# Two-layer model: time-mix, routed experts, masked attention, channel-mix with adapters

A Trainium2 kernel in Tile, and a series of changes to it. Each change is traced through the code, then its result is given.

The kernel keeps the activations of 2 × 1024 tokens in SBUF as `x`; `tmix_in` and `ffn1` work through them in four chunks of 512 tokens. In both each chunk first goes through an adapter, a generator of four steps that leaves its normalised result in columns 1 to 512 of a tile `q`; column 0 carries the last column of the preceding chunk, or zero where a sequence starts. `together` calls the generators of several chunks in the order of a string, so that the adapter of one chunk is traced between the steps of `mix`, `project` or `ffn` of earlier chunks. TensorE writes the products to PSUM tiles such as `ad` and `nv`, and VectorE, ScalarE and GpSimd finish them in SBUF. The framework derives the waits between engines from the accesses in code order, and each tag has a fixed number of slots that a later tile gets when the earlier one has been read for the last time.

## The kernel

This version passes the check below. Parts that the changes do not touch are left out, as marked.

~~~python
from contextlib import ExitStack
import concourse.bass as bass
import concourse.tile as tile
from concourse import mybir
from concourse.ap import dram_disjoint_views
from concourse.masks import make_identity
from concourse._compat import with_exitstack
F32 = mybir.dt.float32
I32 = mybir.dt.int32
U8 = mybir.dt.uint8
AF = mybir.ActivationFunctionType
ALU = mybir.AluOpType
AX = mybir.AxisListType
PSUM = bass.MemoryType.PSUM
DRAM = bass.MemoryType.DRAM
P = 128
B = 2
S = 1024
T = B * S
C = 256
CK = 512
NCK = T // CK
NBLK = T // P
E = 8
CAP = 512
NSLOT = E * CAP
NEAR = 256
BIG = 1.0e30
ROW = C + 16
VEC_W = dict(
# ... lines 31 to 33 left out
VEC_AT = {}
# ... lines 35 to 38 left out
NVEC = _at
def cols(widths):
    at, out = 0, {}
    for n, w in widths:
        out[n] = (at, at + w)
        at += w
    return out, at
WA, NWA = cols([("w1", 256), ("r", 512), ("k", 512), ("v", 512), ("o", 512), ("dw1", 256), ("w2", 256), ("dw2", 256)])
W1C, NW1C = cols([("q", 512), ("k", 512), ("v", 512), ("o", 512)])
W1A, NW1A = cols([("q", 2048), ("k", 2048), ("v", 2048), ("o", 2048)])
WF, NWF = cols([("r", 512), ("k", 512), ("v", 512), ("g", 16)])
D0, ND0 = cols([("wd", 256), ("wu", 256), ("bd", 1), ("bu", 2), ("g", 2), ("b", 2)])
D2, ND2 = cols([("w1", 256), ("w2", 256), ("b1", 1), ("b2", 2), ("g", 2), ("b", 2)])
def tiles(tc, **how):
    return tc.tile_pool(reuse_waits="tile", **how)
class Ctx:
    def vec(self, name, i=0, n=1):
        a, _ = VEC_AT[name]
        return self.vecs[:, a + i : a + i + n]
def staggered(items, *steps):
    for i in range(len(items) + len(steps) - 1):
        for j, step in enumerate(steps):
            if 0 <= i - j < len(items):
                step(items[i - j])
def part(t, table, name, c=None):
    a, b = table[name]
    v = t[:, a:b]
    return v if c is None else v.rearrange("p (c n) -> p c n", c=c)
def setup(k, ctx):
    nc, tc, ins = k.nc, k.tc, k.ins
    cp = ctx.enter_context(tiles(tc, name="const", bufs=1))
    k.vecs = cp.tile([P, NVEC], F32, name="vecs")
    nc.sync.dma_start(out=k.vecs, in_=ins["vecs"])
    k.ident = cp.tile([P, P], F32, name="ident")
    make_identity(nc, k.ident)
    k.avg = cp.tile([P, P], F32, name="avg")
    nc.vector.memset(k.avg, 1.0 / C)
    k.sel64 = cp.tile([P, 2], F32, name="sel64")
# ... lines 77 to 79 left out
    k.ones = cp.tile([P, P], F32, name="ones")
    nc.vector.memset(k.ones, 1.0)
    k.eps = {}
    for n, e in (("ln", 1e-5), ("gn", 0.00064)):
        k.eps[n] = cp.tile([P, 1], F32, name=f"eps_{n}")
        nc.vector.memset(k.eps[n], e)
def load_adapter0(k, pool):
    nc, ins = k.nc, k.ins
    k.d0 = []
    for b in range(B):
        i = nc.sync.value_load(ins["ids"][0:1, b : b + 1], min_val=0, max_val=7)
        t = pool.tile([P, ND0], F32, name=f"d0_{b}")
        nc.sync.dma_start(out=t, in_=ins["d0"][bass.ds(i, 1)].rearrange("o p f -> p (o f)"))
        k.d0.append(t)
def load_attn0(k, pool, raw):
    k.wa = pool.tile([P, NWA], F32, name="wa")
    k.nc.sync.dma_start(out=k.wa, in_=k.ins["wa"])
    lvl = raw.tile([P, 6, P // 4], U8, name="lvl")
    k.nc.sync.dma_start(out=lvl, in_=k.ins["lvl"])
    k.lvl = pool.tile([P, 6, 2 * S // P, P // 4], U8, name="lvls")
    k.nc.gpsimd.tensor_copy(k.lvl, lvl.unsqueeze(2).to_broadcast([P, 6, 2 * S // P, P // 4]))
def load_cond2_0(k, pool):
    nc, ins = k.nc, k.ins
    k.c2w1 = pool.tile([P, 2, 1024], F32, name="c2w1")
    nc.sync.dma_start(out=k.c2w1, in_=ins["c2w1"])
    k.c2w2, k.c2b2 = [], []
    for b in range(B):
        i = nc.sync.value_load(ins["ids"][0:1, 2 + b : 3 + b], min_val=0, max_val=7)
        w = pool.tile([P, 8, C], F32, name=f"c2w2_{b}")
        nc.sync.dma_start(out=w[:, :, 0:192], in_=ins["c2w2"])
        nc.sync.dma_start(out=w[:, :, 192:256], in_=ins["c2we"][bass.ds(i, 1)].rearrange("o p k f -> p (o k) f"))
        v = pool.tile([P, 2], F32, name=f"c2b2_{b}")
# ... lines 112 to 116 left out
def load_late(k, pool):
    nc, ins = k.nc, k.ins
    k.wf = pool.tile([P, NWF], F32, name="wf")
    nc.sync.dma_start(out=k.wf, in_=ins["wf"])
    k.d2 = []
    for b in range(B):
        i = nc.sync.value_load(ins["ids"][0:1, 4 + b : 5 + b], min_val=0, max_val=9)
        t = pool.tile([P, ND2], F32, name=f"d2_{b}")
        nc.sync.dma_start(out=t, in_=ins["d2"][bass.ds(i, 1)].rearrange("o p f -> p (o f)"))
        k.d2.append(t)
def centre_weights(k, sp, pp, packed, table, n_wu, n_bu):
    nc = k.nc
    for t in packed:
        wu, bu = (part(t, table, n) for n in (n_wu, n_bu))
        m = sp.tile([P, 2], F32, name="cwm")
# ... lines 132 to 134 left out
        pb = pp.tile([P, CK], F32, name="nv")
# ... lines 136 to 139 left out
def inverse_root(k, sp, var, eps):
    std = sp.tile(list(var.shape), F32, name="nstd")
    k.nc.scalar.activation(std, var, AF.Sqrt, bias=k.eps[eps])
    rs = sp.tile(list(var.shape), F32, name="nrs")
    k.nc.vector.reciprocal(rs, std)
    return rs
def adapter_steps(k, sp, pp, x, ch, dst, tables, names, hid):
    nc = k.nc
    packed, table = tables
    n_wd, n_wu, n_bd, n_bu = names
    b, t0 = ch // 2, ch * CK
    ts = slice(t0, t0 + CK)
    nb = CK // P
    wd = part(packed[b], table, n_wd, 2)
    wu, bd, bu, g, bb = (part(packed[b], table, n) for n in (n_wu, n_bd, n_bu, "g", "b"))
    both = sp.tile([P, CK], F32, name="both")
    nc.gpsimd.tensor_add(both, x[:, 0, ts], x[:, 1, ts])
    pz = pp.tile([P, CK], F32, name="ad", bufs=2)
    for c in range(2):
        nc.tensor.matmul(pz, lhsT=wd[:, c, :], rhs=x[:, c, ts], start=c == 0, stop=c == 1)
    z = sp.tile([P, CK], F32, name="z")
    nc.scalar.activation(z, pz, AF.Relu, bias=bd)
    pm = pp.tile([P, CK], F32, name="ad", bufs=2)
    nc.tensor.matmul(pm, lhsT=k.avg, rhs=both, start=True, stop=True)
    y = sp.tile([P, 2, CK], F32, name="y")
    for c in range(2):
        nc.vector.tensor_sub(y[:, c, :], x[:, c, ts], pm)
    yield
    py = [pp.tile([P, CK], F32, name="ad", bufs=2) for c in range(2)]
    for c in range(2):
        hs = slice(0, hid) if hid == P else slice(c * hid, (c + 1) * hid)
        nc.tensor.matmul(py[c], lhsT=wu[hs, c * P : (c + 1) * P], rhs=z[hs], start=True, stop=True)
    for c in range(2):
        nc.vector.scalar_tensor_tensor(y[:, c, :], py[c], bu[:, c : c + 1], y[:, c, :], ALU.add, ALU.add)
    sq = sp.tile([P, 2, CK], F32, name="nsq")
    nc.scalar.activation(sq, y, AF.Square)
    both = sp.tile([P, CK], F32, name="both")
    nc.gpsimd.tensor_add(both, sq[:, 0, :], sq[:, 1, :])
    yield
    pv = pp.tile([P, nb], F32, name="nv")
    for j in range(nb):
        nc.tensor.matmul(
            pv[:, j : j + 1], lhsT=both[:, j * P : (j + 1) * P], rhs=k.avg[:, 0:1], start=True, stop=True
        )
    rs = inverse_root(k, sp, pv, "ln")
    yield
    pb = pp.tile([P, CK], F32, name="ad", bufs=2)
    for j in range(nb):
        nc.tensor.matmul(
            pb[:, j * P : (j + 1) * P], lhsT=rs[:, j : j + 1].to_broadcast([P, P]), rhs=k.ident, start=True, stop=True
        )
    for c in range(2):
        t = sp.tile([P, CK], F32, name="t")
        nc.vector.scalar_tensor_tensor(t, y[:, c, :], g[:, c : c + 1], pb, ALU.mult, ALU.mult)
        nc.scalar.activation(dst[:, c, :], t, AF.Identity, bias=bb[:, c : c + 1])
    yield
def adapted(k, sp, pp, x, it, tables, names, hid):
    q = it["q"] = sp.tile([P, 2, CK + 1], F32, name="q", bufs=2)
    if it["ch"] % 2:
        k.nc.vector.tensor_copy(q[:, :, 0:1], it["prev"]["q"][:, :, CK : CK + 1])
    else:
        k.nc.vector.memset(q[:, :, 0:1], 0.0)
    yield from adapter_steps(k, sp, pp, x, it["ch"], q[:, :, 1:], tables, names, hid)
def together(order, **steps):
    for i in order:
        if i in steps:
            next(steps[i])
def tmix_in(k, x, r, kk, w, v):
    nc, tc = k.nc, k.tc
    wa = k.wa
    w1 = part(wa, WA, "w1", 2)
    W = {n: part(wa, WA, n, 2) for n in "rkv"}
# ... lines 212 to 218 left out
    ):
        centre_weights(k, sp, ap, k.d0, D0, "wu", "bu")
        def bank(i, shape=(P, CK)):
            return pp.tile(list(shape), F32, name=f"f{i}")
        def adapt(it):
            return adapted(k, sp, ap, x, it, (k.d0, D0), ("wd", "wu", "bd", "bu"), P)
        def mix(it):
            cur = it["q"][:, :, 1:]
            xx = sp.tile([P, 2, CK], F32, name="xx", bufs=2)
            nc.vector.tensor_sub(xx, it["q"][:, :, 0:CK], cur)
            xm = sp.tile([P, 2, CK], F32, name="xm")
            for c in range(2):
                nc.vector.scalar_tensor_tensor(
                    xm[:, c, :], xx[:, c, :], k.vec("maa_x", c), cur[:, c, :], ALU.mult, ALU.add
                )
            pm = ap.tile([P, CK], F32, name="pa")
            for c in range(2):
                nc.tensor.matmul(pm, lhsT=w1[:, c, :], rhs=xm[:, c, :], start=c == 0, stop=c == 1)
            m = sp.tile([P, CK], F32, name="m")
            nc.scalar.activation(m, pm, AF.Tanh)
            mixed = it["mixed"] = {n: sp.tile([P, 2, CK], F32, name=f"x{n}", bufs=2) for n in "wkvr"}
            yield
            for c in range(2):
                pf = [bank(f) for f in range(4)]
                for f in range(4):
                    fs = slice(f * 32, f * 32 + 32)
                    nc.tensor.matmul(pf[f], lhsT=w2[fs, c * P : (c + 1) * P], rhs=m[fs, :], start=True, stop=True)
                for f, n in enumerate("wkvr"):
                    t = mixed[n][:, c, :]
                    nc.vector.scalar_tensor_tensor(t, pf[f], k.vec(f"maa_{n}", c), xx[:, c, :], ALU.add, ALU.mult)
                    nc.gpsimd.tensor_add(t, t, cur[:, c, :])
                yield
        def project(it):
# ... lines 252 to 256 left out
            dd = sp.tile([P, CK], F32, name="dd")
# ... lines 258 to 272 left out
            for c in range(2):
                e = sp.tile([P, CK], F32, name="ew", bufs=2)
# ... lines 275 to 291 left out
        def centre_values():
            wv = part(wa, WA, "v").rearrange("p (g d) -> p g d", d=64)
            mean = sp.tile([P, 8], F32, name="wvm")
            nc.vector.reduce_sum(mean, wv, axis=AX.X)
            nc.vector.tensor_scalar_mul(mean, mean, 1.0 / 64)
            nc.vector.tensor_sub(wv, wv, mean.unsqueeze(2).to_broadcast([P, 8, 64]))
        its = [dict(ch=ch) for ch in range(NCK)]
        for i in range(NCK + 2):
            steps = {}
            if i == 1:
                centre_values()
            for n, at, step in (("a", i, adapt), ("m", i - 1, mix), ("p", i - 2, project)):
                if 0 <= at < NCK:
                    its[at]["prev"] = its[at - 1]
                    steps[n] = step(its[at])
            together("apmpapmppaamppp", **steps)
def wkv(k, r, kk, w, v, y, x):
    nc, tc = k.nc, k.tc
    NC = S // P
    M = NC - 1
    H = P // 2
# ... lines 313 to 316 left out
    ):
        eye = ap.tile([P, H], F32, name="eye")
        nc.vector.tensor_add(eye, k.ident[:, 0:H], k.ident[:, H:P])
        A = [ap.tile([P, 2, 2, NC, P], F32, name=f"A{b}") for b in range(B)]
# ... lines 321 to 323 left out
        def bank(pp, shape):
            return pp.tile(shape, F32, name="sc", bufs=4)
# ... lines 326 to 370 left out
        def decay(sp, b, l):
            h = 1 << l
            n = 2 * S // (2 * h)
            t2 = tot[b].rearrange("p (n two) -> p n two", two=2)
            kv = kk[b].rearrange("p c (n two h) -> p (c n) two h", two=2, h=h)
            rv = r[b].rearrange("p c (n two h) -> p (c n) two h", two=2, h=h)
            nc.gpsimd.tensor_mul(kv[:, :, 0, :], kv[:, :, 0, :], t2[:, :, 1].unsqueeze(2).to_broadcast([P, n, h]))
            nc.vector.tensor_mul(rv[:, :, 1, :], rv[:, :, 1, :], t2[:, :, 0].unsqueeze(2).to_broadcast([P, n, h]))
            nt = sp.tile([P, n], F32, name=f"tot{l}", bufs=2)
            nc.vector.tensor_mul(nt, t2[:, :, 0], t2[:, :, 1])
            tot[b] = nt
# ... lines 382 to 396 left out
        def states(sp, b):
            kt = sp.tile([P, NC, C], F32, name="kt", bufs=1)
            for n in range(0, M, 2):
                e = min(n + 2, M)
                pk = qp.tile([P, 2, C], F32, name="pk")
# ... lines 402 to 407 left out
            td = sp.tile([P, 2, H, M], F32, name="td")
# ... lines 409 to 413 left out
            pd = sp.tile([P, 2, H, M], F32, name="pd", bufs=1)
            for c in range(2):
                pu = qp.tile([P, NC, H], F32, name="pu")
# ... lines 417 to 427 left out
            st = sp.tile([P, 2, H, M], F32, name="st")
# ... lines 429 to 431 left out
        def output(sp, b, st, n):
            py = [qp.tile([P, 2, 2, 2, H], F32, name=f"py{half}") for half in range(2)]
            for c in range(2):
                for i in range(2):
                    ck = n + i
                    for par in range(2):
                        o = c * P + par * H
                        for half, hs in enumerate(halves):
# ... lines 440 to 446 left out
                            )
                    for own in range(2 if ck else 0):
                        for half, hs in enumerate(halves):
                            at = half if own == 0 else 1 - half
                            nc.tensor.matmul(
                                py[half][hs, c, i, own],
# ... lines 453 to 459 left out
            for a in range(2):
                t = sp.tile([P, 2, 2, H], F32, name="half")
                nc.scalar.copy(t, py[0][:, :, :, a])
                nc.vector.tensor_add(yv[:, :, :, a], t, py[1][:, :, :, 1 - a])
        with tiles(tc, name="wks", bufs=2) as sp, tiles(tc, name="wkp", bufs=1, space=PSUM) as pp:
            for b in range(B):
                ru = sp.tile([P, 2, S], F32, name="ru")
# ... lines 467 to 479 left out
        ):
            outs = [tmix_out(k, gs, gp, y, x, ch) for ch in range(NCK)]
            before = [states(sp, b) for b in range(B)]
            left = []
            for b in range(B):
                for n in range(0, NC, 2):
# ... lines 486 to 489 left out
                    if n % 4 == 2:
                        left.append(outs[(b * S + n * P) // CK])
            for steps in left:
                for _ in steps:
                    pass
def tmix_out(k, sp, pp, y, x, ch):
# ... lines 496 to 499 left out
    sq = sp.tile([P, 2, CK], F32, name="nsq")
    nc.scalar.activation(sq, y[:, :, ts], AF.Square)
    pv = pp.tile([P, nb * 4], F32, name="nv")
    for j in range(nb):
        for c in range(2):
            at = (j * 2 + c) * 2
            nc.tensor.matmul(pv[:, at : at + 2], lhsT=sq[:, c, j * P : (j + 1) * P], rhs=k.sel64, start=True, stop=True)
    rs = inverse_root(k, sp, pv, "gn")
    yield
    l = sp.tile([P, nb * 4, 64], F32, name="nl")
    nc.vector.tensor_copy(l, rs.unsqueeze(2).to_broadcast([P, nb * 4, 64]))
    yn = sp.tile([P, 2, CK], F32, name="yn", bufs=2)
    for c in range(2):
        pb = pp.tile([P, CK], F32, name="nb")
# ... lines 514 to 525 left out
    for c in range(2):
        po = pp.tile([P, CK], F32, name="pw", bufs=2)
# ... lines 528 to 532 left out
def cond2_0(k, x, o, choose, place):
# ... lines 534 to 538 left out
    ):
        end = len(C2CK) - 1
        for ch, (b0, nb) in enumerate(C2CK):
# ... lines 542 to 544 left out
            h = sp.tile([P, 8, CK], F32, name="h")
            for m in range(8):
                ph = pp.tile([P, CK], F32, name="ph")
# ... lines 548 to 554 left out
            for c in range(2):
                po = qp.tile([P, CK], F32, name="po")
# ... lines 557 to 569 left out
def to_tokens(k, pp, src, blk, name):
    nc = k.nc
    pt = pp.tile([P, C], F32, name=name)
    for c in range(2):
        nc.tensor.transpose(pt[:, c * P : (c + 1) * P], src[:, c, blk * P : (blk + 1) * P], k.ident)
    return pt
class Route:
    def __init__(self, k, c2, xs, rp, rt, pp, qp):
# ... lines 578 to 581 left out
        self.ct = rt.tile([P, NBLK, ROW], F32, name="ct")
        self.L = rt.tile([P, NBLK, E], F32, name="L")
        self.top = rt.tile([P, NBLK], F32, name="top")
        self.oh = [rt.tile([P, n, 2, E], F32, name=f"oh{ch}") for ch, (_, n) in enumerate(C2CK)]
        self.cum = rt.tile([P, NBLK, E], F32, name="cum")
        self.at = rt.tile([P, NBLK, 2], F32, name="at")
        self.kept = rt.tile([P, NBLK, 2], F32, name="kept")
        self.si = rt.tile([P, NBLK, 2], I32, name="si")
        self.run = rt.tile([P, 1, 2, E], F32, name="run", bufs=2)
        nc.vector.memset(self.run, 0.0)
        self.tri = tri = rt.tile([P, P], F32, name="tri")
# ... lines 593 to 596 left out
        def iota(name, shape, pattern, base, channel):
            t = rt.tile(shape, F32, name=name)
            nc.gpsimd.iota(
                t, pattern=pattern, base=base, channel_multiplier=channel, allow_small_or_imprecise_dtypes=True
            )
            return t
# ... lines 603 to 611 left out
    def choose(self, ch):
# ... lines 613 to 618 left out
        pl = self.pp.tile([P, CK // P, E], F32, name="pl")[:, 0:nb]
# ... lines 620 to 625 left out
        L = left = self.L[:, bs]
# ... lines 627 to 629 left out
        for kk in range(2):
            if kk == 0:
                mx = self.top[:, bs]
            else:
                mx = self.rt.tile([P, CK // P], F32, name="mx", bufs=2)[:, 0:nb]
            nc.vector.reduce_max(mx, left, axis=AX.X)
            cand = self.rt.tile([P, CK // P, E], F32, name="cand", bufs=2)[:, 0:nb]
            nc.vector.tensor_tensor(cand, left, mx.unsqueeze(2).to_broadcast(N3), ALU.is_equal)
            nc.vector.scalar_tensor_tensor(cand, cand, -16.0, self.ie[:, 0:nb], ALU.mult, ALU.add)
            first = self.rt.tile([P, CK // P], F32, name="first", bufs=2)[:, 0:nb]
# ... lines 640 to 642 left out
            if kk == 0:
                left = self.rt.tile([P, CK // P, E], F32, name="left", bufs=2)[:, 0:nb]
                nc.vector.scalar_tensor_tensor(left, o, -BIG, L, ALU.mult, ALU.add)
    def place(self, ch):
# ... lines 647 to 652 left out
        cum = self.pp.tile(N4, F32, name="pc")[:, 0:nb]
# ... lines 654 to 661 left out
        keep = self.rt.tile(N4, F32, name="keep", bufs=2)[:, 0:nb]
        nc.vector.scalar_tensor_tensor(keep, cum, float(CAP), oh, ALU.is_le, ALU.mult)
        slot = self.rt.tile(N4, F32, name="slots", bufs=2)[:, 0:nb]
# ... lines 665 to 670 left out
        q = self.rt.tile([P, CK // P, 2], F32, name="q", bufs=2)[:, 0:nb]
# ... lines 672 to 682 left out
        run = self.rt.tile([P, 1, 2, E], F32, name="run", bufs=2)
# ... lines 684 to 686 left out
    def finish(self):
# ... lines 688 to 690 left out
        pc = self.pp.tile([P, CK // P, 2, E], F32, name="pc")
        nc.tensor.matmul(pc[:, 0, 0], lhsT=k.ones, rhs=self.run[:, 0, 0], start=True, stop=True)
        c1 = rt.tile([P, E], F32, name="c1")
        nc.vector.tensor_copy(c1, pc[:, 0, 0])
        k.more = rp.tile([P, E, CAP // P], F32, name="more")
# ... lines 696 to 701 left out
        k.cw = rp.tile([P, 2, NBLK], F32, name="cw")
        def bc(t):
            return t.unsqueeze(2).to_broadcast(N3)
        def tile3(name):
            return rt.tile(N3, F32, name=name)
        def tile2(name):
            return rt.tile([P, NBLK], F32, name=name)
# ... lines 709 to 739 left out
def load_counts(k, pool):
    nc, ins = k.nc, k.ins
    k.idx = pool.tile([P, 8, 32], F32, name="idx")
    with tiles(k.tc, name="ldc", bufs=1) as lp:
        ii = lp.tile([P, 8, 32], I32, name="ii")
        nc.sync.dma_start(out=ii, in_=ins["idx"].rearrange("(q p) j -> p q j", p=P))
        mm = lp.tile([P, 8, 32], U8, name="mm")
        nc.sync.dma_start(out=mm, in_=ins["idxm"].rearrange("(q p) j -> p q j", p=P))
        mf = lp.tile([P, 8, 32], F32, name="mf")
# ... lines 749 to 752 left out
    k.lc = pool.tile([P, 8, NEAR], F32, name="lc")
    k.iok = pool.tile([P, S], F32, name="iok")
    nc.gpsimd.iota(k.iok, pattern=[[1, S]], base=0, channel_multiplier=0, allow_small_or_imprecise_dtypes=True)
def count_keys(k, sp, n, qb):
    nc = k.nc
    key = k.iok[:, 0 : n.shape[-1]]
    nc.vector.tensor_scalar(n, key, k.idx[:, qb, 0:1], None, ALU.is_equal)
    for j in range(1, 32):
        nc.vector.scalar_tensor_tensor(n, key, k.idx[:, qb, j : j + 1], n, ALU.is_equal, ALU.add)
    none = sp.tile([P, n.shape[-1]], F32, name="none")
    nc.vector.tensor_scalar(none, n, 0.0, -BIG, ALU.is_equal, ALU.mult)
    nc.vector.tensor_scalar_max(n, n, 1.0)
    nc.scalar.activation(n, n, AF.Ln)
    nc.vector.tensor_add(n, n, none)
def load_expert(k, wp, e):
    nc, ins = k.nc, k.ins
    w1 = wp.tile([P, 2, 1024], F32, name="w1")
    nc.sync.dma_start(out=w1, in_=ins["mw1"][e])
    w2 = wp.tile([P, 8, C], F32, name="w2")
    nc.sync.dma_start(out=w2, in_=ins["mw2"][e])
    return w1, w2
def moe(k, xs, ys, wp, loaded):
# ... lines 775 to 779 left out
    ):
        b2 = cp.tile([P, E * C], F32, name="b2")
        nc.sync.dma_start(out=b2, in_=ins["mb2"].to_broadcast([P, E * C]))
        rows = dram_disjoint_views(ys[:], E * 4)
        own = cp.tile([P, E, 4], F32, name="own")
# ... lines 785 to 787 left out
        for e in range(E):
            w1, w2 = loaded[e]
            xe, more = (sp.tile([P, 4, ROW], F32, name=n) for n in ("xe", "more"))
# ... lines 791 to 797 left out
            empty = sp.tile([P, 4], F32, name="empty")
            nc.vector.scalar_tensor_tensor(empty, no, 0.0, own[:, e], ALU.is_equal, ALU.mult)
            to = sp.tile([P, 4], F32, name="to")
            nc.vector.scalar_tensor_tensor(to, k.more[:, e], float(T), no, ALU.mult, ALU.add)
            row = sp.tile([P, 4], I32, name="row")
            nc.vector.scalar_tensor_tensor(row, to, -1.0, empty, ALU.add, ALU.add)
            xt = sp.tile([P, 2, CAP], F32, name="xt")
            for c in range(2):
                pt = pp.tile([P, CAP], F32, name="pt")
# ... lines 807 to 809 left out
            h = sp.tile([P, 8, CAP], F32, name="h")
            for m in range(8):
                ph = pp.tile([P, CAP], F32, name="ph")
# ... lines 813 to 817 left out
            ye = sp.tile([P, 4, C], F32, name="ye")
            for j in range(4):
                po = pp.tile([P, C], F32, name="po")
# ... lines 821 to 834 left out
def combine(k, x, ys):
    nc, tc = k.nc, k.tc
    with tiles(tc, name="mog", bufs=2) as gp, tiles(tc, name="moq", bufs=2, space=PSUM) as pp:
        for b4 in range(NCK):
            po = [pp.tile([P, CK], F32, name=f"po{c}") for c in range(2)]
            g = [gp.tile([P, 4, C], F32, name=f"g{kk}", bufs=4) for kk in range(2)]
# ... lines 841 to 843 left out
            for j in range(4):
                blk = b4 * 4 + j
                o = gp.tile([P, C], F32, name="o", bufs=4)
# ... lines 847 to 853 left out
def load_cond1(k, pool):
    nc, ins = k.nc, k.ins
    k.w1c = pool.tile([P, NW1C], F32, name="w1c")
    k.bk = pool.tile([P, 4], F32, name="bk")
# ... lines 858 to 863 left out
    u = pool.tile([P, B], F32, name="up")
    nc.sync.dma_start(out=u, in_=ins["up"].to_broadcast([P, B]))
    lam = pool.tile([P, B], F32, name="lam")
    nc.scalar.activation(lam, u, AF.Exp, scale=-5.0)
    nc.vector.tensor_scalar_mul(lam, lam, 10.0)
    k.sel = pool.tile([P, B], F32, name="sel")
    nc.vector.tensor_scalar(k.sel, lam, 1.0, None, ALU.is_ge)
    k.coef = pool.tile([P, B], F32, name="coef")
# ... lines 872 to 874 left out
    k.far = pool.tile([1, B + 1], I32, name="isfar")
def find_far(k, sp, pp):
    nc = k.nc
    far = sp.tile([P, B + 1], F32, name="far")
    nc.vector.reduce_max(far[:, 2:3], k.idx.rearrange("p q j -> p (q j)"), axis=AX.X)
    nc.vector.tensor_scalar(far[:, 2:3], far[:, 2:3], float(NEAR), None, ALU.is_ge)
    nc.vector.tensor_scalar(far[:, 0:2], k.sel, 1.0, None, ALU.is_lt)
    nc.vector.tensor_scalar_add(far[:, 0:2], far[:, 0:2], far[:, 2:3])
    nc.vector.tensor_add(far[:, 2:3], far[:, 0:1], far[:, 1:2])
    pf = pp.tile([1, B + 1], F32, name="pv")
    nc.tensor.matmul(pf, lhsT=k.ones[:, 0:1], rhs=far, start=True, stop=True)
    nc.vector.tensor_copy(k.far, pf)
def cond1_project(k, x, b, pp, qT, kT, v, keys):
# ... lines 888 to 891 left out
    for t0 in range(0, S, CK):
        for m in range(2):
            for dst, w, end in ((qT, wq, S), (kT, wk, keys)):
# ... lines 895 to 897 left out
                pq = pp.tile([P, CK], F32, name="pq")
# ... lines 899 to 907 left out
                if dst is qT:
                    nc.vector.tensor_scalar(dst[:, m, ls], pq[:, 0:n], k.vec("bq", m), 0.25, ALU.add, ALU.mult)
                else:
                    for par in range(2):
                        g = 2 * m + par
# ... lines 913 to 915 left out
    for j in range(0, keys // P, 2):
        pv = pp.tile([P, 2, C], F32, name="pv")
# ... lines 918 to 927 left out
def cond1_divide(k, sp, bank, aU, aT, qs):
    nc = k.nc
    a = sp.tile([P, 16, 16], F32, name="a")
    def divide():
        pa = bank([P, 4, P])
        for g in range(4):
            nc.tensor.transpose(pa[:, g, :], aU[g], k.ident)
        p4 = pa.rearrange("p g (r d) -> p (g r) d", d=32)
        rd = sp.tile([P, 16], F32, name="rd")
        nc.vector.reciprocal(rd, p4[:, :, 16])
        nc.vector.tensor_mul(a, p4[:, :, 0:16], rd.unsqueeze(2).to_broadcast([P, 16, 16]))
    def back():
        pb = bank([P, 4, P])
        a2 = a.rearrange("p h d -> p (h d)")
        for c in range(2):
            nc.tensor.transpose(pb[:, c, :], a2[:, c * P : (c + 1) * P], k.ident)
        for c in range(2):
            nc.vector.tensor_scalar_add(aT[:, c, qs], pb[:, c, :], k.vec("bv", c))
    return [divide, back]
def cond1_output(k, b, o, aT, bank, halves=(0, 1)):
    nc = k.nc
    wo = part(k.w1c, W1C, "o", 2)
    def step(half, c):
        ts = slice(b * S + half * CK, b * S + (half + 1) * CK)
        ls = slice(half * CK, (half + 1) * CK)
        po = bank([P, CK])
        for i in range(2):
            nc.tensor.matmul(po, lhsT=wo[:, i, c * P : (c + 1) * P], rhs=aT[:, i, ls], start=i == 0, stop=i == 1)
        nc.scalar.activation(o[:, c, ts], po, AF.Identity, bias=k.vec("bo", c))
    return [lambda half=half, c=c: step(half, c) for half in halves for c in range(2)]
def cond1_near(k, x, o, ys):
    nc, tc = k.nc, k.tc
    nkb = NEAR // P
    with tiles(tc, name="l1r", bufs=2) as rp:
        its = []
        with tiles(tc, name="l1a", bufs=2, space=PSUM) as pp:
            combine(k, x, ys)
            find_far(k, rp, pp)
            for b in range(B):
                qT = rp.tile([P, 2, S], F32, name="qT")
                kT = rp.tile([P, 4, NEAR], F32, name="kT")
                v = rp.tile([P, nkb, 16, 32], F32, name="v")
                aT = rp.tile([P, 2, S], F32, name="aT")
                cond1_project(k, x, b, pp, qT, kT, v, NEAR)
                its += [dict(at=(b, q0, g), qT=qT, kT=kT, v=v, aT=aT) for q0 in range(0, 8, 2) for g in range(4)]
        with (
            tiles(tc, name="l1s", bufs=2) as sp,
            tiles(tc, name="l1p", bufs=1, space=PSUM) as pp,
        ):
            def scores(it):
                b, q0, g = it["at"]
                it["ps"] = [pp.tile([P, 2, NEAR], F32, name=f"ps{i}") for i in range(4)]
# ... lines 980 to 990 left out
            def weights(it, half):
                b, q0, g = it["at"]
                for i in (2 * half, 2 * half + 1):
                    pe = sp.tile([P, 2, NEAR], F32, name="pe", bufs=10)
                    for j in range(2):
                        nm = sp.tile([P, 1], F32, name="nm", bufs=4)
# ... lines 997 to 1008 left out
            def turn(it, half):
                ptps = []
                for i in (2 * half, 2 * half + 1):
                    ptp = pp.tile([P, nkb, 2, P], F32, name="ptp", bufs=2)
                    for j in range(2):
                        for kb in range(nkb):
                            nc.tensor.transpose(ptp[:, kb, j, :], it["pe"][i][:, j, kb * P : (kb + 1) * P], k.ident)
                    ptps.append(ptp)
                for copy, ptp in zip((nc.vector.tensor_copy, nc.scalar.copy), ptps):
                    pt = sp.tile([P, nkb, 2, P], F32, name="pt", bufs=8)
                    copy(pt, ptp)
                    it.setdefault("pt", []).append(pt)
# ... lines 1021 to 1023 left out
            def bank(shape):
                spare.append(spare.pop(0))
                return pp.tile(shape, F32, name=spare[-1])
            def values(it):
                b, q0, g = it["at"]
                for _ in range(2 if len(later) > 4 else 1):
                    if later:
                        later.pop(0)()
                if g == 0:
                    state["aU"] = sp.tile([P, 4, 2, P], F32, name="aU")
                aU = state["aU"]
                po = pp.tile([P, 2, P], F32, name="po")
# ... lines 1036 to 1050 left out
                if q0 % 4 == 2:
                    later.extend(cond1_output(k, b, o, it["aT"], bank, [q0 // 4]))
            for i in range(len(its) + 2):
                it, ahead = (its[j] if 0 <= j < len(its) else None for j in (i, i - 1))
                if it:
                    scores(it)
# ... lines 1057 to 1059 left out
                if i >= 2:
                    values(its[i - 2])
                if it:
                    weights(it, 1)
                    turn(it, 0)
            spare += [f"ps{i}" for i in range(4)]
            if len(later) > 4:
                later[-5], later[-4] = later[-4], later[-5]
            for step in later:
                step()
def cond1_any(k, x, o, b):
    tc = k.tc
    with tiles(tc, name="l1r", bufs=1) as rp:
        qT = rp.tile([P, 2, S], F32, name="qT")
        kT = rp.tile([P, 4, S], F32, name="kT")
        v = rp.tile([P, 8, 16, 32], F32, name="v")
        aT = rp.tile([P, 2, S], F32, name="aT")
# ... lines 1077 to 1084 left out
        with tiles(tc, name="l1o", bufs=4, space=PSUM) as pp:
            for step in cond1_output(k, b, o, aT, lambda shape: pp.tile(shape, F32, name="po")):
                step()
def cond1_heads(k, b, qT, kT, v, aT, sp, pp, tp):
    nc, ins = k.nc, k.ins
    state = {}
    def scores(it):
        qb, h0 = it["at"]
        if h0 == 0:
            mk8 = sp.tile([P, S], U8, name="mk8")
            nc.sync.dma_start(out=mk8, in_=ins["mask"][qb * P : (qb + 1) * P, :])
            mk = sp.tile([P, S], F32, name="mk", bufs=1)
            nc.vector.tensor_scalar_add(mk, mk8, -1.0)
            t = state["bias", qb] = sp.tile([P, S], F32, name="bias")
# ... lines 1099 to 1101 left out
        ps = [pp.tile([P, S], F32, name=f"ps{i}", bufs=1) for i in range(2)]
# ... lines 1103 to 1114 left out
        for i in range(2):
            pe = sp.tile([P, S], F32, name="pe", bufs=4)
            nm = sp.tile([P, 1], F32, name="nm")
# ... lines 1118 to 1129 left out
    def turn(it):
        it["pt"] = []
        for pe in it["pe"]:
            pt = sp.tile([P, 8, P], F32, name="pt", bufs=4)
            for half in range(2):
                ptp = pp.tile([P, 4, P], F32, name="ptp")
# ... lines 1136 to 1138 left out
                if half == 0:
                    nc.vector.tensor_copy(pt[:, 0:4], ptp)
                else:
                    nc.scalar.copy(pt[:, 4:8], ptp)
            it["pt"].append(pt)
    def values(it):
        qb, h0 = it["at"]
        if h0 == 0:
            state["aU"] = sp.tile([P, 4, P], F32, name="aU")
        if h0 % 4 == 0:
            state["po"] = tp.tile([P, P], F32, name="po")
# ... lines 1150 to 1162 left out
        if h0 == 14:
            bank = lambda shape: tp.tile(shape, F32, name="pa")
            for step in cond1_divide(k, sp, bank, [aU[:, g, :] for g in range(4)], aT, slice(qb * P, (qb + 1) * P)):
                step()
    staggered([dict(at=(qb, h)) for qb in range(8) for h in range(0, 16, 2)], scores, turn, values)
def load_attn1(k, pool, names):
    for n in names:
        k.w1a[n] = pool.tile([P, 2048], F32, name=f"w1a{n}")
        k.nc.sync.dma_start(out=k.w1a[n], in_=part(k.ins["w1a"], W1A, n))
def attn1(k, ci, x):
    nc, tc = k.nc, k.tc
    wk, wv = (k.w1a[n].rearrange("p (c n) -> p c n", c=2) for n in "kv")
    NB = S // P
    G = S // 16
    with tiles(tc, name="a1r", bufs=1) as rp, tiles(tc, name="a1s", bufs=2) as sp:
        tri = rp.tile([P, 2, P], F32, name="tri")
        nc.gpsimd.memset(tri, 1.0)
        wbs = rp.tile([P, 4, G + 2 * P + G], F32, name="wbs")
# ... lines 1181 to 1202 left out
        near = rp.tile([P, 2, P], U8, name="near")
        for i, t in enumerate((wbs[:, 3, left], wbs[:, 0, right])):
            nc.vector.tensor_scalar(near[:, i], t, 0.0, None, ALU.is_ge)
        for b in range(B):
            kT = rp.tile([P, 8, S], F32, name="kT")
            v = rp.tile([P, NB, 1024], F32, name="v")
            g = rp.tile([P, 2, 2, G], F32, name="g")
            sk = rp.tile([P, 8, G], F32, name="sk")
            sv = rp.tile([P, 8, 2, 64], F32, name="sv")
# ... lines 1212 to 1217 left out
            with tiles(tc, name="a1a", bufs=3, space=PSUM) as pp:
                for m in range(8):
                    ms = slice(m * P, (m + 1) * P)
                    for half in range(2):
                        ts = slice(b * S + half * CK, b * S + (half + 1) * CK)
                        ls = slice(half * CK, (half + 1) * CK)
                        pq = pp.tile([P, CK], F32, name="pq")
# ... lines 1225 to 1227 left out
                    pg = pp.tile([P, G], F32, name="pg", bufs=2)
# ... lines 1229 to 1231 left out
                for half in range(2):
                    hs = slice(half * CK, (half + 1) * CK)
                    for j in range(NB):
                        pv = pp.tile([P, CK], F32, name="pv")
# ... lines 1236 to 1240 left out
                        if j % 2:
                            nc.scalar.copy(v[:, j, hs], pv)
                        else:
                            nc.vector.tensor_copy(v[:, j, hs], pv)
                    pv = pp.tile([P, CK], F32, name="pv")
# ... lines 1246 to 1260 left out
def attn1_heads(k, b, x, ci, kT, v, sk, sv, masks, rp, sp, pp, yp):
# ... lines 1262 to 1265 left out
    NB = S // P
    G = S // 16
    rows = {}
    W = 2 * P + G
    def inner(n):
        return 0 < n < NB - 1
    def queries(n):
        qT = rp.tile([P, 8, 2 * P], F32, name="qT", bufs=2)
        for m in range(0, 8, 4):
            pq = pp.tile([P, 4, 2 * P], F32, name="ps")
# ... lines 1276 to 1286 left out
    def scores(it):
# ... lines 1288 to 1292 left out
        k0 = max(0, n - 1) * P
        nk = 3 * P if inner(n) else 2 * P
        hps = [slice(64 * i, 64 * i + 64) for i in range(2)]
        keys = (slice(3 * P - nk, 3 * P), slice(G, G + nk))
# ... lines 1297 to 1299 left out
        for pair in range(2):
            ps = pp.tile([P, 2, CK], F32, name="ps")
            pe = sp.tile([P, 2, W], F32, name="pe", bufs=4)
            den = sp.tile([P, 2], F32, name="den", bufs=4)
            nm = sp.tile([P, 2], F32, name="nm", bufs=4)
# ... lines 1305 to 1314 left out
            for i in range(2):
                nc.vector.tensor_tensor_reduce(
                    out=pe[:, i],
                    in0=ps[:, i, used[i]],
                    in1=wbs[:, 0 if n == 0 else 3 if n == NB - 1 else 1 + i, (1 - i) * G : (1 - i) * G + W],
                    scale=-1.0,
                    scalar=0.0,
# ... lines 1322 to 1328 left out
            extra = sp.tile([P, 2], F32, name="extra", bufs=3)
            nc.scalar.activation(extra, nm, AF.Exp)
            rd = sp.tile([P, 2], F32, name="rd", bufs=3)
# ... lines 1332 to 1336 left out
    def turn(it):
        n, m = it["at"]
        pt = [yp.tile([P, 4, P], F32, name=f"pt{j}") for j in range(2)]
        pts = yp.tile([P, 2, P], F32, name="pts")
        for pair in range(2):
            pe = it["pe"][pair].rearrange("p i w -> p (i w)")
            for i in range(2):
                for j in range(2):
                    at = i * 3 * P + j * P
                    nc.tensor.transpose(pt[1 - j if i and inner(n) else j][:, 2 * pair + i, :], pe[:, at : at + P], k.ident)
            nc.tensor.transpose(pts[:, pair, :], pe[:, 2 * P : 3 * P], k.ident)
        ptt = it["pt"] = sp.tile([P, 3, 4, P], F32, name="ptt")
        its = it["pts"] = sp.tile([P, 2, P], F32, name="ptts")
        nc.scalar.copy(ptt[:, 0], pt[0])
        if inner(n):
            for i in range(2):
                nc.vector.tensor_mul(ptt[:, 1 + i], pt[1], tri[:, i : i + 1, :].to_broadcast([P, 4, P]))
        else:
            nc.vector.tensor_copy(ptt[:, 1], pt[1])
        nc.scalar.copy(its, pts)
    def values(it):
        n, m = it["at"]
        k0 = max(0, n - 1)
        if inner(n):
            blocks = [(0, v[:, n]), (1, v[:, n - 1]), (2, v[:, n + 1])]
        else:
            blocks = [(0, v[:, k0]), (1, v[:, k0 + 1])]
        blocks.append((3, sv.rearrange("p m i d -> p (m i d)")))
        if m % 4 == 0:
            rows["py"] = yp.tile([P, 4, P], F32, name="py")
        py = rows["py"]
        for pair in range(2):
            for j, keys in blocks:
                for i in range(2):
                    hs = slice((2 * (m + pair) + i) * 64, (2 * (m + pair) + i) * 64 + 64)
                    nc.tensor.matmul(
                        py[64 * i : 64 * i + 64, (m + pair) % 4, :],
                        lhsT=keys[:, hs],
                        rhs=it["pts"][:, pair, :] if j == 3 else it["pt"][:, j, 2 * pair + i, :],
                        start=j == 0,
                        stop=j == 3,
                    )
        m += 1
        if m % 4 == 3:
            if n % 2 == 0 and m == 3:
                rows["yT"] = rp.tile([P, 8, 2 * P], F32, name="yT")
# ... lines 1383 to 1386 left out
    def output(n):
        yT = rows["yT"]
        ts = slice(b * S + (n - 1) * P, b * S + (n + 1) * P)
        po = pp.tile([P, 2, CK], F32, name="ps")
        for c in range(2):
            for m in range(8):
                nc.tensor.matmul(
                    po[:, c, 0 : 2 * P], lhsT=wo[:, m, c * P : (c + 1) * P], rhs=yT[:, m, :], start=m == 0, stop=m == 7
                )
        nc.vector.tensor_add(x[:, :, ts], x[:, :, ts], po[:, :, 0 : 2 * P])
# ... lines 1397 to 1400 left out
def ffn1(k, x, out):
# ... lines 1402 to 1407 left out
    ):
        centre_weights(k, sp, ap, k.d2, D2, "w2", "b2")
        def adapt(it):
            return adapted(k, sp, ap, x, it, (k.d2, D2), ("w1", "w2", "b1", "b2"), 64)
        def ffn(it):
            ch = it["ch"]
            cur, prev = it["q"][:, :, 1:], it["q"][:, :, 0:CK]
            df = sp.tile([P, 2, CK], F32, name="df")
            nc.vector.tensor_sub(df, cur, prev)
            mix = {n: sp.tile([P, 2, CK], F32, name=f"x{n}") for n in "rk"}
            def mixed(n):
                for c in range(2):
                    nc.vector.scalar_tensor_tensor(
                        mix[n][:, c, :], df[:, c, :], k.vec(f"mu{n}", c), prev[:, c, :], ALU.mult, ALU.add
                    )
            def tokens(l, w, j0):
                t = pp.tile([P, 2, C], F32, name="f")
                for j in range(2):
                    js = slice((j0 + j) * P, (j0 + j + 1) * P)
                    for i in range(2):
                        nc.tensor.matmul(t[:, j, :], lhsT=l[:, i, js], rhs=w[:, i, :], start=i == 0, stop=i == 1)
                return t
            mixed("k")
            ka = sp.tile([P, 2, CK], F32, name="ka")
            for c in range(2):
                pk = pp.tile([P, CK], F32, name="f")
                for i in range(2):
                    nc.tensor.matmul(
                        pk, lhsT=wk[:, i, c * P : (c + 1) * P], rhs=mix["k"][:, i, :], start=i == 0, stop=i == 1
                    )
                nc.scalar.activation(ka[:, c, :], pk, AF.Relu)
            nc.gpsimd.tensor_mul(ka, ka, ka)
            yield
            mixed("r")
            o = sp.tile([P, 4, C], F32, name="o")
            for j in range(0, 4, 2):
                nc.scalar.activation(o[:, j : j + 2, :], tokens(mix["r"], wr, j), AF.Sigmoid)
                yield
            for j in range(0, 4, 2):
                px = pp.tile([P, 2, C], F32, name="f")
                for jj in range(2):
                    t0 = (ch * 4 + j + jj) * P
                    for c in range(2):
                        nc.tensor.transpose(px[:, jj, c * P : (c + 1) * P], x[:, c, t0 : t0 + P], k.ident)
                yield
                oj = o[:, j : j + 2, :]
                nc.vector.tensor_mul(oj, oj, tokens(ka, wv, j))
                nc.vector.tensor_add(oj, oj, px)
                t0 = (ch * 4 + j) * P
                nc.sync.dma_start(out=out[t0 : t0 + 2 * P, :].rearrange("(j p) f -> p j f", p=P), in_=oj)
                yield
        its = [dict(ch=ch) for ch in range(NCK)]
        for i in range(NCK + 1):
            steps = {}
            for n, at, step in (("a", i, adapt), ("f", i - 1, ffn)):
                if 0 <= at < NCK:
                    its[at]["prev"] = its[at - 1]
                    steps[n] = step(its[at])
            together("afaffaffaff", **steps)
@with_exitstack
def program(ctx: ExitStack, tc: tile.TileContext, ins, out):
    k = Ctx()
    k.nc, k.tc, k.ins = tc.nc, tc, ins
    nc = tc.nc
    dp = ctx.enter_context(tc.tile_pool(name="dram", bufs=1, space=DRAM))
    xs = dp.tile([2 * NSLOT + 2 * T, ROW], F32, name="xs")
    ys = dp.tile([3 * T + NSLOT, C], F32, name="ys")
    xp = ctx.enter_context(tiles(tc, name="xres", bufs=1))
    x = xp.tile([P, 2, T], F32, name="x")
    xv = ins["xT"].rearrange("(c p) t -> p c t", p=P)
    setup(k, ctx)
    for ch in range(NCK):
        ts = slice(ch * CK, (ch + 1) * CK)
        nc.scalar.dma_start(out=x[:, :, ts], in_=xv[:, :, ts])
    lp = ctx.enter_context(tiles(tc, name="late", bufs=1))
    with tiles(tc, name="w0", bufs=1) as wp:
        load_adapter0(k, wp)
        with tiles(tc, name="rkwv", bufs=1) as ap:
            r, kk, w = ([ap.tile([P, 2, S], F32, name=f"{n}{b}") for b in range(B)] for n in "rkw")
            v = ap.tile([P, NBLK, C], F32, name="v")
            with tiles(tc, name="zero", bufs=1) as zp:
                load_attn0(k, wp, zp)
                load_late(k, lp)
                z = zp.tile([P, ROW], F32, name="z")
# ... lines 1492 to 1500 left out
            with tiles(tc, name="y0", bufs=1) as yp:
                y = yp.tile([P, 2, T], F32, name="y")
                wkv(k, r, kk, w, v, y, x)
    k.w1a = {}
    with tiles(tc, name="c", bufs=1) as cp, tiles(tc, name="w3k", bufs=1, side="right") as kp:
        c2 = cp.tile([P, 2, T], F32, name="c2")
# ... lines 1507 to 1538 left out
    def pm(w):
        c = w.shape[0] // P
        return w.reshape(c, P, -1).transpose(1, 0, 2).reshape(P, -1)
    def pv(v):
        return v.reshape(-1, P).T
    def twice(w, axis):
        return np.concatenate([w, w], axis)
    def quads(w):
        w = w.reshape(2, 4, 2, 16, *w.shape[1:])
        return w.swapaxes(1, 2).reshape(256, *w.shape[4:])
# ... lines 1549 to 1584 left out
    def pack(parts, table):
        return np.concatenate([parts[n] for n in table], -1)
# ... lines 1587 to 1607 left out
def kernel(**inputs):
# ... lines 1609 to 1612 left out
    ins = {
        n[3:]: nc.dram_tensor(n, v.shape, mybir.dt.from_np(v.dtype), kind="ExternalInput").ap()
        for n, v in arrays.items()
    }
    out = nc.dram_tensor("out_x", (T, C), F32, kind="ExternalOutput").ap()
# ... lines 1618 to 1622 left out
~~~

## The check

Each version is built for the chip and then run in the instruction-level simulator with its race detector on. The run must end, and the outputs must be finite and agree with the reference within bounds. A version can fail by a data race (a PSUM bank conflict among them), a semaphore race, a deadlock, NaN or inf, wrong values, a read of memory that it has not written, or a refusal by the build. The simulator fills memory that was never written with NaN and refuses most reads of bytes that still belong to an earlier tile. Tile gives a tile its slot at its first write; tiles of one tag take their slots in the order in which the code first writes them, while other ready work may be reordered; a deadlock over slots is found when the kernel is built.

## Change 1, to the kernel above

~~~diff
--- before.py
+++ after.py
@@ -161,7 +161,7 @@
     nc.scalar.activation(z, pz, AF.Relu, bias=bd)
     pm = pp.tile([P, CK], F32, name="ad", bufs=2)
     nc.tensor.matmul(pm, lhsT=k.avg, rhs=both, start=True, stop=True)
-    y = sp.tile([P, 2, CK], F32, name="y")
+    y = sp.tile([P, 2, CK], F32, name="y", bufs=2)
     for c in range(2):
         nc.vector.tensor_sub(y[:, c, :], x[:, c, ts], pm)
     yield
@@ -171,7 +171,7 @@
         nc.tensor.matmul(py[c], lhsT=wu[hs, c * P : (c + 1) * P], rhs=z[hs], start=True, stop=True)
     for c in range(2):
         nc.vector.scalar_tensor_tensor(y[:, c, :], py[c], bu[:, c : c + 1], y[:, c, :], ALU.add, ALU.add)
-    sq = sp.tile([P, 2, CK], F32, name="nsq")
+    sq = sp.tile([P, 2, CK], F32, name="nsq", bufs=2)
     nc.scalar.activation(sq, y, AF.Square)
     both = sp.tile([P, CK], F32, name="both")
     nc.gpsimd.tensor_add(both, sq[:, 0, :], sq[:, 1, :])
@@ -194,7 +194,7 @@
         nc.scalar.activation(dst[:, c, :], t, AF.Identity, bias=bb[:, c : c + 1])
     yield
 def adapted(k, sp, pp, x, it, tables, names, hid):
-    q = it["q"] = sp.tile([P, 2, CK + 1], F32, name="q", bufs=2)
+    q = it["q"] = sp.tile([P, 2, CK + 1], F32, name="q", bufs=3)
     if it["ch"] % 2:
         k.nc.vector.tensor_copy(q[:, :, 0:1], it["prev"]["q"][:, :, CK : CK + 1])
     else:
@@ -296,15 +296,17 @@
             nc.vector.tensor_scalar_mul(mean, mean, 1.0 / 64)
             nc.vector.tensor_sub(wv, wv, mean.unsqueeze(2).to_broadcast([P, 8, 64]))
         its = [dict(ch=ch) for ch in range(NCK)]
-        for i in range(NCK + 2):
+        for i in range(NCK):
+            its[i]["prev"] = its[i - 1]
+        together("aabababb", a=adapt(its[0]), b=adapt(its[1]))
+        for i in range(NCK + 1):
             steps = {}
-            if i == 1:
+            if i == 0:
                 centre_values()
-            for n, at, step in (("a", i, adapt), ("m", i - 1, mix), ("p", i - 2, project)):
+            for n, at, step in (("a", i + 2, adapt), ("m", i, mix), ("p", i - 1, project)):
                 if 0 <= at < NCK:
-                    its[at]["prev"] = its[at - 1]
                     steps[n] = step(its[at])
-            together("apmpapmppaamppp", **steps)
+            together("apmpapmpapamppp", **steps)
 def wkv(k, r, kk, w, v, y, x):
     nc, tc = k.nc, k.tc
     NC = S // P
~~~

The change runs the adapters of `tmix_in` two chunks ahead of `mix`, interleaves the first two in a prologue, and gives `y`, `nsq` and `q` more slots. Two things are to be checked: whether column `CK` of each even chunk's `q` is written before the next chunk's `adapted` copies it, and whether three slots of `q` cover every chunk still to be read.

The string `"aabababb"` runs a1 a2 b1 a3 b2 a4 b3 b4, where a is `adapt(its[0])` and b is `adapt(its[1])`. Column `CK` of chunk 0's `q` is the last column of `dst`, which is written only in the fourth step, a4, by `nc.scalar.activation(dst[:, c, :], t, AF.Identity, bias=bb[:, c : c + 1])`. Chunk 1 is odd, so b1 issues `k.nc.vector.tensor_copy(q[:, :, 0:1], it["prev"]["q"][:, :, CK : CK + 1])`. That is the third step of eight, and a4 is the sixth.

When the copy is traced, the memset of column 0 is the one write chunk 0's `q` has had. Waits follow code order, so the copy has no write of column `CK` to wait for, and a4's write is ordered behind it.

Three slots hold chunks 0, 1 and 2. Chunk 3 takes chunk 0's slot in trip 1, after the three `m` steps of `mix(its[0])` in trip 0, and its own copy follows all four steps of chunk 2. The slots suffice; the prologue's copy reads a column never written.

Verdict: it reads memory that it has not written, or goes out of bounds.

Result: the version read memory that it had not written, or went out of bounds.

~~~text
RuntimeError: Attempt to read data for sbuf tensor q_201 (id: 32) accessed memory that's uninitialized
~~~

## Change 2, to the kernel above

~~~diff
--- before.py
+++ after.py
@@ -161,7 +161,7 @@
     nc.scalar.activation(z, pz, AF.Relu, bias=bd)
     pm = pp.tile([P, CK], F32, name="ad", bufs=2)
     nc.tensor.matmul(pm, lhsT=k.avg, rhs=both, start=True, stop=True)
-    y = sp.tile([P, 2, CK], F32, name="y")
+    y = sp.tile([P, 2, CK], F32, name="y", bufs=2)
     for c in range(2):
         nc.vector.tensor_sub(y[:, c, :], x[:, c, ts], pm)
     yield
@@ -171,7 +171,7 @@
         nc.tensor.matmul(py[c], lhsT=wu[hs, c * P : (c + 1) * P], rhs=z[hs], start=True, stop=True)
     for c in range(2):
         nc.vector.scalar_tensor_tensor(y[:, c, :], py[c], bu[:, c : c + 1], y[:, c, :], ALU.add, ALU.add)
-    sq = sp.tile([P, 2, CK], F32, name="nsq")
+    sq = sp.tile([P, 2, CK], F32, name="nsq", bufs=2)
     nc.scalar.activation(sq, y, AF.Square)
     both = sp.tile([P, CK], F32, name="both")
     nc.gpsimd.tensor_add(both, sq[:, 0, :], sq[:, 1, :])
@@ -194,12 +194,13 @@
         nc.scalar.activation(dst[:, c, :], t, AF.Identity, bias=bb[:, c : c + 1])
     yield
 def adapted(k, sp, pp, x, it, tables, names, hid):
-    q = it["q"] = sp.tile([P, 2, CK + 1], F32, name="q", bufs=2)
-    if it["ch"] % 2:
-        k.nc.vector.tensor_copy(q[:, :, 0:1], it["prev"]["q"][:, :, CK : CK + 1])
-    else:
+    q = it["q"] = sp.tile([P, 2, CK + 1], F32, name="q", bufs=3)
+    if it["ch"] % 2 == 0:
         k.nc.vector.memset(q[:, :, 0:1], 0.0)
     yield from adapter_steps(k, sp, pp, x, it["ch"], q[:, :, 1:], tables, names, hid)
+def pass_on(k, it, its):
+    if it["ch"] % 2 == 0:
+        k.nc.vector.tensor_copy(its[it["ch"] + 1]["q"][:, :, 0:1], it["q"][:, :, CK : CK + 1])
 def together(order, **steps):
     for i in order:
         if i in steps:
@@ -223,6 +224,7 @@
         def adapt(it):
             return adapted(k, sp, ap, x, it, (k.d0, D0), ("wd", "wu", "bd", "bu"), P)
         def mix(it):
+            pass_on(k, it, its)
             cur = it["q"][:, :, 1:]
             xx = sp.tile([P, 2, CK], F32, name="xx", bufs=2)
             nc.vector.tensor_sub(xx, it["q"][:, :, 0:CK], cur)
@@ -296,15 +298,15 @@
             nc.vector.tensor_scalar_mul(mean, mean, 1.0 / 64)
             nc.vector.tensor_sub(wv, wv, mean.unsqueeze(2).to_broadcast([P, 8, 64]))
         its = [dict(ch=ch) for ch in range(NCK)]
-        for i in range(NCK + 2):
+        together("aabababb", a=adapt(its[0]), b=adapt(its[1]))
+        for i in range(NCK + 1):
             steps = {}
-            if i == 1:
+            if i == 0:
                 centre_values()
-            for n, at, step in (("a", i, adapt), ("m", i - 1, mix), ("p", i - 2, project)):
+            for n, at, step in (("a", i + 2, adapt), ("m", i, mix), ("p", i - 1, project)):
                 if 0 <= at < NCK:
-                    its[at]["prev"] = its[at - 1]
                     steps[n] = step(its[at])
-            together("apmpapmppaamppp", **steps)
+            together("apmpapmpapamppp", **steps)
 def wkv(k, r, kk, w, v, y, x):
     nc, tc = k.nc, k.tc
     NC = S // P
@@ -1411,6 +1413,7 @@
             return adapted(k, sp, ap, x, it, (k.d2, D2), ("w1", "w2", "b1", "b2"), 64)
         def ffn(it):
             ch = it["ch"]
+            pass_on(k, it, its)
             cur, prev = it["q"][:, :, 1:], it["q"][:, :, 0:CK]
             df = sp.tile([P, 2, CK], F32, name="df")
             nc.vector.tensor_sub(df, cur, prev)
@@ -1461,7 +1464,6 @@
             steps = {}
             for n, at, step in (("a", i, adapt), ("f", i - 1, ffn)):
                 if 0 <= at < NCK:
-                    its[at]["prev"] = its[at - 1]
                     steps[n] = step(its[at])
             together("afaffaffaff", **steps)
 @with_exitstack
~~~

The change moves the carry of the last column into `pass_on`, called by `mix` and `ffn`, runs the adapters of `tmix_in` two chunks ahead, and adds slots to `y`, `nsq` and `q`. Two things are to be checked: whether the next chunk's `q` exists and its column 0 is filled before any read, and whether the interleaved prologue can always get its `ad` and `y` slots.

The prologue `"aabababb"` creates the `q` of chunks 0 and 1 and finishes both adapters. Trip i runs `adapt(its[i + 2])` and `mix(its[i])`. In trip 0 `pass_on` copies chunk 0's column 512 into chunk 1, whose column 0 `mix(its[1])` reads in trip 1. In trip 2 it copies from chunk 2, finished in trip 0, into chunk 3, created in trip 1. In `ffn1` the string `"afaffaffaff"` begins with a, so chunk i's tile exists when the first f calls `pass_on` for chunk i - 1, finished a trip earlier.

The prologue first writes its `ad` tiles as pz, pm, py, py of a; pz, pm, py, py of b; then `pb` of a and `pb` of b, over two slots. b's pz and pm wait for a2's adds into a's `y`. b's py pair waits for the reads of b's pz into `z` and of b's pm into `y`, and that `y` has the second slot. a's `pb` waits for the add of b's first py into the same `y`. Even with one slot of `both`, b1's add into it waits for a3's matmuls into `nv`, which need no `ad`. No wait leads back.

Verdict: it passes the check.

Result: the version passed the check.

## Change 3, to the kernel above

~~~diff
--- before.py
+++ after.py
@@ -194,12 +194,13 @@
         nc.scalar.activation(dst[:, c, :], t, AF.Identity, bias=bb[:, c : c + 1])
     yield
 def adapted(k, sp, pp, x, it, tables, names, hid):
-    q = it["q"] = sp.tile([P, 2, CK + 1], F32, name="q", bufs=2)
-    if it["ch"] % 2:
-        k.nc.vector.tensor_copy(q[:, :, 0:1], it["prev"]["q"][:, :, CK : CK + 1])
-    else:
+    q = it["q"] = sp.tile([P, 2, CK + 1], F32, name="q", bufs=3)
+    if it["ch"] % 2 == 0:
         k.nc.vector.memset(q[:, :, 0:1], 0.0)
     yield from adapter_steps(k, sp, pp, x, it["ch"], q[:, :, 1:], tables, names, hid)
+def pass_on(k, it, its):
+    if it["ch"] % 2 == 0:
+        k.nc.vector.tensor_copy(its[it["ch"] + 1]["q"][:, :, 0:1], it["q"][:, :, CK : CK + 1])
 def together(order, **steps):
     for i in order:
         if i in steps:
@@ -223,6 +224,7 @@
         def adapt(it):
             return adapted(k, sp, ap, x, it, (k.d0, D0), ("wd", "wu", "bd", "bu"), P)
         def mix(it):
+            pass_on(k, it, its)
             cur = it["q"][:, :, 1:]
             xx = sp.tile([P, 2, CK], F32, name="xx", bufs=2)
             nc.vector.tensor_sub(xx, it["q"][:, :, 0:CK], cur)
@@ -1411,6 +1413,7 @@
             return adapted(k, sp, ap, x, it, (k.d2, D2), ("w1", "w2", "b1", "b2"), 64)
         def ffn(it):
             ch = it["ch"]
+            pass_on(k, it, its)
             cur, prev = it["q"][:, :, 1:], it["q"][:, :, 0:CK]
             df = sp.tile([P, 2, CK], F32, name="df")
             nc.vector.tensor_sub(df, cur, prev)
@@ -1461,7 +1464,6 @@
             steps = {}
             for n, at, step in (("a", i, adapt), ("f", i - 1, ffn)):
                 if 0 <= at < NCK:
-                    its[at]["prev"] = its[at - 1]
                     steps[n] = step(its[at])
             together("afaffaffaff", **steps)
 @with_exitstack
~~~

The change gives `q` three slots and moves the carry of an even chunk's last column from `adapted` to `pass_on`, called at the start of `mix` and `ffn`. Two things are to be checked: whether `its[it["ch"] + 1]["q"]` has been created whenever `pass_on` runs, and whether column `CK` of the even chunk and column 0 of the odd one are each written before they are read.

In `tmix_in` trip i runs `adapt(its[i])`, `mix(its[i - 1])` and `project(its[i - 2])` by `"apmpapmppaamppp"`. Its first letter is a, and that call sets `it["q"]` for chunk i; the first m comes third and calls `pass_on` for chunk i - 1. The copy acts for chunks 0 and 2, in trips 1 and 3, where chunks 1 and 3 have just been created. In `ffn1` the string `"afaffaffaff"` also puts a before f. With `NCK` = 4, `it["ch"] + 1` is at most 3 in that copy.

Column `CK` of an even chunk is written by the activation into `dst` in the fourth a of its own trip, and each string holds four a's, so the copy one trip later follows it. Column 0 of the odd chunk is written by that copy and read one trip later, by `nc.vector.tensor_sub(xx, it["q"][:, :, 0:CK], cur)` or `nc.vector.tensor_sub(df, cur, prev)`. Even chunks keep the memset. Chunks 0, 1 and 2 take separate slots; chunk 3 takes chunk 0's in trip 3, while `mix` and `ffn` of chunk 0 ran in trip 1.

Verdict: it passes the check.

Result: the version passed the check.

## Change 4, to the kernel above

~~~diff
--- before.py
+++ after.py
@@ -161,7 +161,7 @@
     nc.scalar.activation(z, pz, AF.Relu, bias=bd)
     pm = pp.tile([P, CK], F32, name="ad", bufs=2)
     nc.tensor.matmul(pm, lhsT=k.avg, rhs=both, start=True, stop=True)
-    y = sp.tile([P, 2, CK], F32, name="y")
+    y = sp.tile([P, 2, CK], F32, name="y", bufs=2)
     for c in range(2):
         nc.vector.tensor_sub(y[:, c, :], x[:, c, ts], pm)
     yield
@@ -171,7 +171,7 @@
         nc.tensor.matmul(py[c], lhsT=wu[hs, c * P : (c + 1) * P], rhs=z[hs], start=True, stop=True)
     for c in range(2):
         nc.vector.scalar_tensor_tensor(y[:, c, :], py[c], bu[:, c : c + 1], y[:, c, :], ALU.add, ALU.add)
-    sq = sp.tile([P, 2, CK], F32, name="nsq")
+    sq = sp.tile([P, 2, CK], F32, name="nsq", bufs=2)
     nc.scalar.activation(sq, y, AF.Square)
     both = sp.tile([P, CK], F32, name="both")
     nc.gpsimd.tensor_add(both, sq[:, 0, :], sq[:, 1, :])
@@ -194,7 +194,7 @@
         nc.scalar.activation(dst[:, c, :], t, AF.Identity, bias=bb[:, c : c + 1])
     yield
 def adapted(k, sp, pp, x, it, tables, names, hid):
-    q = it["q"] = sp.tile([P, 2, CK + 1], F32, name="q", bufs=2)
+    q = it["q"] = sp.tile([P, 2, CK + 1], F32, name="q", bufs=3)
     if it["ch"] % 2:
         k.nc.vector.tensor_copy(q[:, :, 0:1], it["prev"]["q"][:, :, CK : CK + 1])
     else:
~~~

The change sets two slots for `y` and `nsq` and three for `q` in the adapter code, and leaves the order of the steps as it was. Two things are to be checked: whether the larger pools of `tmix_in` and `ffn1` still fit in SBUF, and whether the previous chunk's `q` still holds its column `CK` when `adapted` copies it.

`y` and `nsq` are 4096 bytes per partition and `q` is 4104, so one more slot of each adds 12,296 bytes. In `tmix_in`, `xx` and the `x{n}` tiles ask for `bufs=2`, so the pool's own count is read as one; its printed tags then come to 88,160 bytes. The printed tiles of `x`, `late`, `w0` and `rkwv` take 111,792. The sum, 199,952, leaves about 12,800 of the about 208 KiB that the Trainium skill's page "SBUF — State Buffer" calls usable; `ident`, `avg` and `ones` need 1536 of that. The printed tags of `ffn1`, at two slots each and three of `q`, come to 82,024.

Column `CK` is written by the activation into `dst` in the adapter's fourth step. `"apmpapmppaamppp"` and `"afaffaffaff"` each hold four a's, so a chunk's adapter ends within its own trip, and the next chunk's copy is traced a trip later, behind that write. The copy is itself the first write of the odd chunk's tile. With three slots that tile never takes the one of the chunk before it; chunk 3 takes chunk 0's, used by `mix` and `ffn` in trip 1.

Verdict: it passes the check.

Result: the version passed the check.

## Change 5, on top of change 2

~~~diff
--- before.py
+++ after.py
@@ -224,7 +224,6 @@
         def adapt(it):
             return adapted(k, sp, ap, x, it, (k.d0, D0), ("wd", "wu", "bd", "bu"), P)
         def mix(it):
-            pass_on(k, it, its)
             cur = it["q"][:, :, 1:]
             xx = sp.tile([P, 2, CK], F32, name="xx", bufs=2)
             nc.vector.tensor_sub(xx, it["q"][:, :, 0:CK], cur)
~~~

The change removes the call of `pass_on` from `mix` and keeps the one in `ffn`. Two things are to be checked: whether column 0 of each odd chunk's `q` in `tmix_in` is written before the subtraction into `xx` reads it, and whether each `q` tile still gets its slot in order when its first write comes from `adapter_steps`.

The subtraction `nc.vector.tensor_sub(xx, it["q"][:, :, 0:CK], cur)` reads columns 0 to 511 of `q`. `adapted` writes column 0 by memset only under `if it["ch"] % 2 == 0:`, and `adapter_steps` receives `q[:, :, 1:]`, columns 1 to 512. In the version it starts from, `pass_on` was called in `mix` and in `ffn`; what is left is `ffn`, which works on the tiles of `ffn1`.

Chunk 1's `q` in `tmix_in` is therefore filled in the prologue's last b step, columns 1 to 512, and in trip 0 `mix(its[0])` no longer adds column 0. Trip 1 starts `mix(its[1])`, whose first instruction is the subtraction: in each half of the tile 511 of its 512 columns are written and one is not.

The first writes come in the order chunk 0 (memset in the first a), chunk 1 (activation in the last b), chunk 2 (memset in trip 0), chunk 3 (activation in trip 1). The first three fill three slots, and chunk 3 takes chunk 0's after `mix(its[0])`. The slots are in order; the read of chunk 1's column 0 is of memory never written.

Verdict: it reads memory that it has not written, or goes out of bounds.

Result: the version read memory that it had not written, or went out of bounds.

~~~text
RuntimeError: Attempt to read data for sbuf tensor q_225 (id: 38) accessed memory that's partially uninitialized
~~~

## Change 6, on top of change 2

~~~diff
--- before.py
+++ after.py
@@ -161,7 +161,7 @@
     nc.scalar.activation(z, pz, AF.Relu, bias=bd)
     pm = pp.tile([P, CK], F32, name="ad", bufs=2)
     nc.tensor.matmul(pm, lhsT=k.avg, rhs=both, start=True, stop=True)
-    y = sp.tile([P, 2, CK], F32, name="y", bufs=2)
+    y = sp.tile([P, 2, CK], F32, name="y")
     for c in range(2):
         nc.vector.tensor_sub(y[:, c, :], x[:, c, ts], pm)
     yield
~~~

The change drops `bufs=2` from `y` in `adapter_steps`, so that the tag takes its pool's default number of slots. Two things are to be checked: whether the last read of `y` by `adapt(its[0])` can be reached without any `ad` tile that waits for the `y` of `adapt(its[1])`, and whether each adapter of the prologue reads its own `y` until its last step.

The last read of a's `y` is in a4, `nc.vector.scalar_tensor_tensor(t, y[:, c, :], g[:, c : c + 1], pb, ALU.mult, ALU.mult)`, and needs `pb`, an `ad` tile. `"aabababb"` runs a1 a2 b1 a3 b2 a4, so after a2 the `ad` tiles are first written as b's `pz`, `pm`, `py[0]`, `py[1]`, then a's `pb`, over two slots. `pz` is freed once `z` is computed, and `py[0]` takes its slot. `pm` is freed only by `nc.vector.tensor_sub(y[:, c, :], x[:, c, ts], pm)` and `py[0]` only by the add into `y`; both need b's `y`.

Each adapter writes `y` in its first step and reads it until its fourth. `mix` asks the same `sp` for `bufs=2` to give `xx` a second slot, so the default is one, and a's `y` holds it through a4.

The circle closes. b's `y` waits for a4. a4 waits for `pb`, whose turn follows b's `py[1]`. `py[1]` waits for one of two `ad` slots, held by `pm` and `py[0]`, whose readers wait for b's `y`.

Verdict: it deadlocks.

Result: the version deadlocked.

~~~text
DeadlockException: Deadlock detected!
Tile y_235 (needed by I-236, InstTensorTensor from kernel.py::166) is waiting for a slot of tag 'y' (without tag= or offset=, a tile's tag is its name) of pool 'mxs' (bufs=1); all of that tag's slots are held by y_212.
Tile ad_248 (needed by I-250, InstMatmult from kernel.py::171) is waiting for a slot of tag 'ad' (without tag= or offset=, a tile's tag is its name) of pool 'adp' (bufs=2); all of that tag's slots are held by ad_233, ad_247.
If the tiles on a line above must be live at the same time, raise bufs= for their tag or give some of them another tag.
  line 1620, in kernel: with tile.TileContext(nc) as tc:
~~~
